# A change to a kernel

A Trainium2 kernel in raw Bass. Each change is traced through the code before it is run; then its result is given, and at the end why.

## The inputs

From the reference program:

~~~python
kernel_name = 'mk_sandwich_d1_jaxref_r2_48c96b'
~~~

The reference program's inputs, by name, type and shape:

~~~text
L0_attn_r: float32 [8, 2048, 512]
L0_attn_B_re: float32 [64]
L0_attn_B_im: float32 [64]
L0_attn_C_re: float32 [512, 64]
L0_attn_C_im: float32 [512, 64]
L0_attn_P_re: float32 [64]
L0_attn_P_im: float32 [64]
L0_attn_Q_re: float32 [64]
L0_attn_Q_im: float32 [64]
L0_attn_diag_re: float32 [64]
L0_attn_diag_im: float32 [64]
L0_attn_step: float32 [1]
L0_attn_D: float32 [1]
L0_ffn_wf: float32 [512, 512]
L0_ffn_uf: float32 [512, 512]
L0_ffn_bf: float32 [512]
L0_ffn_wi: float32 [512, 512]
L0_ffn_ui: float32 [512, 512]
L0_ffn_bi: float32 [512]
L0_ffn_wc: float32 [512, 512]
L0_ffn_uc: float32 [512, 512]
L0_ffn_bc: float32 [512]
L0_ffn_wo: float32 [512, 512]
L0_ffn_uo: float32 [512, 512]
L0_ffn_bo: float32 [512]
L0_ffn_in_c: float32 [512]
~~~

## The kernel

This version passes the check below. Parts that the changes do not touch are left out, as marked.

~~~python
import math
import numpy as np
import concourse.bass as bass
from concourse import mybir
from contextlib import ExitStack
F32 = mybir.dt.float32
F16 = mybir.dt.float16
I32 = mybir.dt.int32
ALU = mybir.AluOpType
ACT = mybir.ActivationFunctionType
AX = mybir.AxisListType
L, B, H, N = 2048, 8, 512, 64
NK = 16
G = 32
NG = H // G
EPS = 1e-5
WORDS = 53000
# ... lines 18 to 23 left out
SM_COS = SM_BO + 512
SM_SIN = SM_COS + 16
SM_ID = SM_SIN + 16
SM_DM = SM_ID + 128
SM_ONE = SM_DM + 64
# ... lines 29 to 34 left out
class Queue:
    def __init__(self):
        self.items = []
    def add(self, fn, wait=(), inc=None, by=1):
        self.items.append((fn, list(wait), inc, by))
        if inc is None:
            return None
        inc.n += by
        return (inc, inc.n)
    def hold(self, wait):
        self.items.append((None, list(wait), None, 0))
    def play(self, eng):
        seen = {}
        for fn, wait, inc, by in self.items:
            for t in wait:
# ... lines 50 to 52 left out
                if seen.get(s, 0) < v:
                    eng.wait_ge(s.handle, v)
# ... lines 55 to 58 left out
            if inc is not None:
                ins.then_inc(inc.handle, by)
def s4_lstm_program(nc, x, xr, xg, wts, cst, small, four, out):
    ctx = ExitStack()
    with ctx:
        big = ctx.enter_context(nc.sbuf_tensor("big", [128, WORDS], F32))
        bank = [ctx.enter_context(nc.psum_tensor(f"bank{i}", [128, 512], F32)) for i in range(8)]
        kpad = nc.dram_tensor("kpad", (H, 256), F32, kind="Internal")
        yd = nc.dram_tensor("yd", (NG, 128, NK, B, G), F32, kind="Internal").ap()
        wd = nc.dram_tensor("wd", (8, 128, 2, 4, 512), F16, kind="Internal").ap()
        pe, act, dve, pool, sp = (Queue() for _ in range(5))
        sems = []
        def sem(name):
            s = Sem(ctx.enter_context(nc.semaphore(name)))
            sems.append(s)
            return s
        top = [0]
        def take(n):
            a = top[0]
            top[0] += n
            assert top[0] <= WORDS, top[0]
            return big[:, a:a + n]
        def copy(e, o, i):
            return e.tensor_copy(o, i)
        def bc(ap, n):
            return ap.unsqueeze(2).to_broadcast([128, ap.shape[1], n])
        def bm(ap, n):
            return ap.unsqueeze(1).to_broadcast([128, n, ap.shape[1]])
        sm = take(SM_END)
        invS = take(4)
        ident = sm[:, SM_ID:SM_ID + 128]
        one = sm[:, SM_ONE:SM_ONE + 128]
        mhalf = sm[:, SM_MH:SM_MH + 1]
        s_sm = sem("s_sm")
        t_sm = sp.add(lambda e: e.dma_start(sm, small), inc=s_sm, by=16)
        keep = top[0]
        Cst = take(512)
        Ak = take(7 * 128).rearrange("p (k n) -> p k n", k=7)
        RT = take(128)
        Gm = take(128)
        mv = take(256).rearrange("p (t s) -> p t s", s=2)
        M, T, u, X, Y = [None] * 2, [None] * 2, [None] * 3, [None] * 2, [None] * 2
        def chans(n):
            return take(n * 256).rearrange("p (k h b) -> p k h b", k=n, h=G)
# ... lines 103 to 112 stand in the diff
        mx = take(8)
        scl = take(16).rearrange("p (r n) -> p r n", r=2)
        top[0] = conv0
        s_cst, s_four, s_kp = sem("s_cst"), sem("s_four"), sem("s_kp")
        s_dv, s_pl, s_ac, s_pe = sem("s_dv"), sem("s_pl"), sem("s_ac"), sem("s_pe")
        s_x = [sem(f"s_x{i}") for i in range(3)]
# ... lines 119 to 131 stand in the diff
        waste = take(512)
        xv = xr.rearrange("b k s h -> k s b h")
        t_x, t_stat = {}, {}
        def load_x(k):
# ... lines 136 to 143 stand in the diff
        def P(fn, *wait):
            return pool.add(fn, wait=[(s_pl, s_pl.n), *wait], inc=s_pl)
        def tt(o, a, b, op):
            return lambda e: e.tensor_tensor(o, a, b, op)
        def ts(o, a, s1, op0, s2=None, op1=None):
            if op1 is None:
                return lambda e: e.tensor_scalar(o, a, s1, None, op0)
            return lambda e: e.tensor_scalar(o, a, s1, s2, op0, op1)
        PB = sm[:, SM_PB:SM_PB + 520].rearrange("p (r n) -> p r n", r=8)
        Lr, Li, Br, Bi, Pr, Pi, Qr, Qi = (PB[:, r, :] for r in range(8))
        rr = [rowt[:, r, :] for r in range(24)]
        col = lambda r: r[:, 64:65]
        row = lambda r: r[:, 0:64]
        cosl = sm[:, SM_COS:SM_COS + 16]
        sinl = sm[:, SM_SIN:SM_SIN + 16]
        dmod = sm[:, SM_DM:SM_DM + 64]
        MUL, ADD, SUB = ALU.mult, ALU.add, ALU.subtract
# ... lines 161 to 169 left out
        HPr, HPi, HQr, HQi, LHr, LHi, QBr, QBi, QPr, QPi, Tr, Ti = rr[7:19]
# ... lines 171 to 179 left out
        def cmul(E_, orr, oi, ar, ai, br_, bi_, w1, w2):
            E_(tt(w1, ar, br_, MUL))
            E_(tt(w2, ai, bi_, MUL))
            E_(tt(orr, w1, w2, SUB))
            E_(tt(w1, ar, bi_, MUL))
            E_(tt(w2, ai, br_, MUL))
            return E_(tt(oi, w1, w2, ADD))
# ... lines 187 to 220 left out
        D(ts(w2, dmod, sg[7], MUL))
        D(tt(ei, w2, w1, SUB))
        E0 = EE[0][:, 0, :]
        D(lambda e: copy(e, E0[0:64, 0:64], er[0:64, :]))
        D(lambda e: e.tensor_scalar(E0[0:64, 64:128], ei[0:64, :], -1.0, None, MUL))
# ... lines 226 to 249 stand in the diff
            t = D(tt(dr, bc(cosl, 64), bm(nLr, 16), MUL))
            t = A(lambda e: e.activation(q1, dr, ACT.Square), t)
            D(tt(q2, bc(cosl, 64), bm(row(Li), 16), MUL))
            t2_ = D(tt(di, bc(s2, 64), q2, SUB))
            t = A(lambda e: e.activation(q3, di, ACT.Square), t2_)
            freq["sq"] = t
        def rec():
# ... lines 257 to 279 stand in the diff
            D(tt(n1, n1, n2, ADD))
            D(lambda e: e.reciprocal(n1, n1))
            D(tt(n2, k10r, k11r, MUL))
            D(tt(n3, k10i, k11i, MUL))
            D(tt(n2, n2, n3, ADD))
            D(tt(kr, n2, n1, MUL))
            D(tt(n2, k10i, k11r, MUL))
# ... lines 287 to 326 stand in the diff
        NB = 5
        t_aggr, t_mv = {}, {}
        def stats(k):
            i = k % 2
            for b in range(NB):
                t = dve.add(lambda e, b=b: e.bn_stats(st6[:, i, b, :], xt[k % 3][:, b, :]), wait=[t_x[k], t_aggr.get(k - 2)], inc=s_dv)
            for b in range(NB, 8):
                A(lambda e, b=b: e.activation(waste, xt[k % 3][:, b, :], ACT.Copy, accum_out=sums[:, i, 0, b - NB:b - NB + 1]), t_x[k])
            A(lambda e: e.activation(sums[:, i, 1, 0:8 - NB], sums[:, i, 0, 0:8 - NB], ACT.Copy, scale=-1.0 / H))
            A(lambda e: e.activation(mvk[:, k, NB:8, 0], sums[:, i, 0, 0:8 - NB], ACT.Copy, scale=1.0 / H))
            for b in range(NB, 8):
                ta = A(lambda e, b=b: e.activation(waste, xt[k % 3][:, b, :], ACT.Square, bias=sums[:, i, 1, b - NB:b - NB + 1],
                                                   accum_out=sums[:, i, 2, b - NB:b - NB + 1]))
            t_stat[k] = [t, ta]
            ta = A(lambda e: e.activation(mvk[:, k, NB:8, 1], sums[:, i, 2, 0:8 - NB], ACT.Copy, scale=1.0 / H))
            for b in range(NB):
# ... lines 343 to 377 stand in the diff
                VW(ts(invS[:, g:g + 1], scl[:, 0, g:g + 1], 2.0 ** -13, MUL))
                t_w[g, "s"] = VW(lambda e: e.reciprocal(scl[:, 1, g:g + 1], invS[:, g:g + 1]))
            def cut():
# ... lines 381 to 392 stand in the diff
        s_un, s_st, s_xe, s_mm, s_me, s_cv, s_gl, s_u0 = (sem(n) for n in ("s_un", "s_st", "s_xe", "s_mm", "s_me", "s_cv", "s_gl", "s_n0"))
        t_u, t_un, t_T, t_cv, t_gl, t_xe, t_me, t_y = {}, {}, {}, {}, {}, {}, {}, {}
# ... lines 395 to 401 stand in the diff
            src = bass.AP(kpad, g * G * 256, [[1, 128], [256, G], [1, 128]])
            t_T[g] = sp.add(lambda e: e.dma_start(T[g % 2], src), wait=[*w, freq["kp"]], inc=s_T[g % 2], by=16)
# ... lines 404 to 412 stand in the diff
        def state(g, k):
# ... lines 414 to 424 stand in the diff
        def outm(g, i):
            k, h0, h1 = pieces[i]
            n = n_mm[0]
            n_mm[0] += 1
            Mg = M[g % 2]
            w = 1 if k < 0 else 2 ** k
            lo = 0 if k < 0 else w
            o = bM[n % 2][:, 0:(h1 - h0) * w].rearrange("p (h t) -> p h t", t=w)
            if k < 0:
# ... lines 434 to 440 stand in the diff
        def conv(g, j):
# ... lines 442 to 448 stand in the diff
                t_cv.setdefault(g, []).append(t)
            if j % 2:
                h0 = 2 * j - 2
                w = [t] + ([t_y[g - 2]] if g >= 2 else [])
                oy = Y[g % 2].rearrange("p k b h -> p (k b) h")[:, :, h0:h0 + 4]
                t_cb[n_bank[0]] = t_gl[g] = act.add(
                    lambda e: e.activation(oy, bk[:, :].rearrange("p (h c) -> p c h", h=4), ACT.Gelu), wait=w, inc=s_gl)
                n_bank[0] += 1
# ... lines 457 to 516 stand in the diff
        inv = [invS[:, g:g + 1] for g in range(4)]
        bias = sm[:, SM_BIAS:SM_BIAS + 12].rearrange("p (g m) -> p g m", g=3)
        in_c = sm[:, SM_INC:SM_INC + 4]
        bo = sm[:, SM_BO:SM_BO + 512]
        bG = [(bank[0], bank[1]), (bank[2], bank[3])]
        bT, bH = bank[4:6], bank[6:8]
        s_xl = [sem(f"s_xl{i}") for i in range(R1)]
        s_yl = [sem(f"s_yl{i}") for i in range(2)]
        s_o = [sem(f"s_o{i}") for i in range(2)]
        (s_pr, s_tp, s_hi, s_lo, s_gm, s_ga, s_c, s_b0, s_hm, s_hd, s_th, s_hv, s_rs) = (
            sem(n) for n in ("s_pr", "s_tp", "s_hi", "s_lo", "s_gm", "s_ga", "s_c", "s_b0", "s_hm", "s_hd", "s_th", "s_hv", "s_rs"))
        t_xl, t_yl, t_x1, t_x2, t_tp, t_hi, t_lo, t_y2 = {}, {}, {}, {}, {}, {}, {}, {}
        t_h, t_hres = {}, {}
        n_t = [0]
        t_tb = {}
        def load_unit(q):
            j = q // 4
# ... lines 534 to 544 stand in the diff
            return pool.add(tt(v, v, mhalf, ALU.pow), wait=[t], inc=s_rs)
        t_r1, t_r2 = {}, {}
        def V1(fn, *w):
            return dve.add(fn, wait=[(s_pr, s_pr.n), *w], inc=s_pr)
        def prep_stat(q, c, bi, n):
            st, k = stt_[n % 4], 2 * q + c
            V1(lambda e: e.bn_stats(st[:, 0:6], yt[k % 2][:, :, bi, :]), t_yl[k], t_r2.get(n - 4))
            t_r1[n] = rsqrt(st[:, 7:8], V1(lambda e: e.bn_aggr(st[:, 6:8], st[:, 0:6])))
        def prep_add(q, c, bi, n):
            i, k, st, x2k = 2 * q + bi, 2 * q + c, stt_[n % 4], x2[n % 2]
# ... lines 555 to 560 left out
        def prep_norm(q, c, bi, n):
            i, st = 2 * q + bi, stt_[n % 4]
            t_x2[n] = V1(ts(x2[n % 2], x1[i % R1][:, c, :], st[:, 6:7], SUB, st[:, 7:8], MUL), t_r2[n])
        def prep_turn(q, c, bi, n):
            i = 2 * q + bi
            bk, x2k, dst = bT[n % 2], x2[n % 2], x2T[i % R]
            for kt in range(4):
                t = pe.add(lambda e, kt=kt: e.transpose(bk[:, kt * 128:(kt + 1) * 128], x2k[:, kt * 128:(kt + 1) * 128], ident),
                           wait=[t_x2[n], t_lo.get(n - 2)], inc=s_tp if kt == 3 else None)
# ... lines 570 to 572 left out
            th = act.add(lambda e: e.activation(hi, ps, ACT.Copy), wait=[t, t_h.get(i - R)], inc=s_hi)
            t_lo[n] = t_lo[i, c, "x"] = dve.add(tt(lo, ps, hi, SUB), wait=[th], inc=s_lo)
        parts = [(0, 0), (0, 1), (1, 0)]
        t_c, t_ga, t_cg = {}, {}, {}
        def xpart(i, m):
            src, b = x2T[i % R], i % 8
            bk = bG[m % 2]
            w = [t_lo[i, 0, "x"], t_lo[i, 1, "x"], *t_ga.get((i * 4 + m) - 2, [])]
            for g in range(3):
                o = bk[g // 2][:, (g % 2) * 256:(g % 2) * 256 + 256]
                for n, (kt, (lw, lx)) in enumerate((kt, p) for kt in range(4) for p in parts):
                    last = b == 0 and n == 11
                    t = pe.add(lambda e, g=g, o=o, kt=kt, lw=lw, lx=lx, n=n, last=last: e.matmul(
                        o, W[2 * g][:, lw, kt, m * 128:(m + 1) * 128], src[:, lx, kt, :],
                        start=(n == 0 and g != 1), stop=last, skip_group_check=True),
                        wait=[*w, t_W[2 * g]], inc=s_gm if last else None)
                if b == 0:
                    t_cg[i, m, g] = t
        def cpart(i, m):
            src = cb[(i - 1) % 2]
            bk = bG[m % 2]
            for g in range(3):
                o = bk[g // 2][:, (g % 2) * 256:(g % 2) * 256 + 256]
                for n, (kt, (lw, lx)) in enumerate((kt, p) for kt in range(4) for p in parts):
                    t = pe.add(lambda e, g=g, o=o, kt=kt, lw=lw, lx=lx, n=n: e.matmul(
                        o, W[2 * g + 1][:, lw, kt, m * 128:(m + 1) * 128], src[:, lx, kt, :],
                        start=False, stop=(n == 11), skip_group_check=True),
                        wait=[t_c[i - 1, kt], t_W[2 * g + 1]], inc=s_gm if n == 11 else None)
# ... lines 601 to 622 left out
        t_b0 = None
        def first_bias():
            D2 = lambda fn, *w: dve.add(fn, wait=[(s_b0, s_b0.n), *w], inc=s_b0)
            D2(lambda e: copy(e, inc16[:, 0, :], in_c))
            t = D2(tt(inc16[:, 1, :], in_c, inc16[:, 0, :], SUB))
            for g in range(3):
                for m in range(4):
                    o = bank[6][:, g * 4 + m:g * 4 + m + 1]
                    for n, (kt, (lw, lx)) in enumerate((kt, p) for kt in range(4) for p in parts):
                        tm = pe.add(lambda e, g=g, m=m, o=o, kt=kt, lw=lw, lx=lx, n=n: e.matmul(
                            o, W[2 * g + 1][:, lw, kt, m * 128:(m + 1) * 128], inc16[:, lx, kt:kt + 1], start=(n == 0), stop=(n == 11)),
                            wait=[t, t_W[2 * g + 1]], inc=s_hm if n == 11 else None)
            for g in range(3):
                t = D2(lambda e, g=g: e.scalar_tensor_tensor(bias0[:, g, :], bank[6][:, g * 4:g * 4 + 4], inv[g], bias[:, g, :], MUL, ADD), tm)
            return t
        n_h, n_o = [0], [0]
        t_hb, t_hp, t_ho = {}, {}, {}
        def last_state(j):
            src = cb[(8 * j + 7) % 2]
            for c in range(2):
                n = n_h[0]
                n_h[0] += 1
                bk = bH[n % 2]
                for a, (kt, (lw, lx)) in enumerate((kt, p) for kt in range(4) for p in parts):
                    t = pe.add(lambda e, bk=bk, c=c, a=a, kt=kt, lw=lw, lx=lx: e.matmul(
                        bk[:, :], src[:, lx, kt, c * 128:(c + 1) * 128], W[7][:, lw, kt, :], start=(a == 0), stop=(a == 11)),
                        wait=[t_c[8 * j + 7, kt], t_W[7], t_hb.get(n - 2), t_b0], inc=s_hm if a == 11 else None)
                t_hb[n] = dve.add(lambda e, bk=bk, c=c: e.scalar_tensor_tensor(cu[:, c, :], bk[:, :], inv[3], bo, MUL, ADD), wait=[t], inc=s_hd)
# ... lines 651 to 653 left out
        def head_mm(i, c):
# ... lines 655 to 658 left out
            bk, src, k = bH[n % 2], x2T[i % R], o % 3
            for a, (kt, (lw, lx)) in enumerate((kt, p) for kt in range(4) for p in parts):
                t = pe.add(lambda e, a=a, kt=kt, lw=lw, lx=lx: e.matmul(
                    bk[:, :], src[:, lx, kt, c * 128:(c + 1) * 128], W[6][:, lw, kt, :], start=(a == 0), stop=(a == 11)),
                    wait=[t_W[6], t_hb.get(n - 2)], inc=s_hm if a == 11 else None)
            t_h[i] = t
            t = t_hb[n] = dve.add(lambda e: e.scalar_tensor_tensor(hp[k], bk[:, :], inv[3], cu[:, c, :], MUL, ADD),
                                  wait=[t, (s_hd, s_hd.n), t_hp.get(o - 3)], inc=s_hd)
            t_hp[o, "t"] = act.add(lambda e: e.activation(hp[k], hp[k], ACT.Tanh), wait=[t], inc=s_th)
            return i, c, o
        def head_stat(i, c, n):
            st = sth[n % 3]
            V2(lambda e: e.bn_stats(st[:, 0:6], hp[n % 3]), t_hp[n, "t"])
            t_hp[n, "r"] = rsqrt(st[:, 7:8], V2(lambda e: e.bn_aggr(st[:, 6:8], st[:, 0:6])))
        def head_out(i, c, n):
            j, b, k, st = i // 8, i % 8, n % 2, sth[n % 3]
            t_hp[n] = V2(ts(ho[k], hp[n % 3], st[:, 6:7], SUB, st[:, 7:8], MUL), t_hp[n, "r"], t_ho.get(n - 2))
# ... lines 676 to 697 stand in the diff
                heads.append(head_mm(8 * j + n // 2, n % 2))
            if 1 <= n <= 16:
                head_stat(*heads[-1 if n == 16 else -2])
            if n >= 2:
                head_out(*heads.pop(0))
        for j in range(8):
# ... lines 704 to 717 stand in the diff
                    if b:
                        cpart(i, m)
                    gates(i, m)
# ... lines 721 to 733 left out
        def _(e):
            sp.play(e)
        @block.scalar
        def _(e):
            act.play(e)
        @block.vector
        def _(e):
            dve.play(e)
        @block.gpsimd
        def _(e):
            pool.play(e)
        @block.tensor
        def _(e):
            pe.play(e)
_WN = ["wf", "uf", "wi", "ui", "wc", "uc", "wo", "uo"]
def kernel(**inputs):
# ... lines 750 to 756 left out
    wts = np.ascontiguousarray(np.stack([a[f"L0_ffn_{n}"].T.reshape(4, 128, 512).transpose(1, 0, 2).reshape(128, 2048) for n in _WN]))
    cst = np.ascontiguousarray(np.concatenate([a["L0_attn_C_re"].T, a["L0_attn_C_im"].T], 0))
# ... lines 759 to 786 left out
    for name, arr in (("x", x), ("xr", xr), ("xg", xg), ("wts", wts), ("cst", cst), ("small", small), ("four", four)):
        arrays[name] = arr
        args.append(nc.dram_tensor(name, arr.shape, _mybir.dt.from_np(arr.dtype), kind="ExternalInput").ap())
# ... lines 790 to 793 left out
~~~

## The check

Each version is built for the chip and then run in the instruction-level simulator with its race detector on. The run must end, and the outputs must be finite and agree with the reference within bounds. A version can fail by a data race, a semaphore race, a deadlock, NaN or inf, wrong values, a read of memory that it has not written, or a refusal by the build. The simulator fills memory that was never written with NaN and refuses most reads of bytes that still belong to an earlier tile.

## Change 1, to the kernel above

~~~diff
--- before.py
+++ after.py
@@ -103,10 +103,14 @@
         def cols():
             return take(4096).rearrange("p (h t) -> p h t", h=G)
         w_at = [top[0], top[0] + 4096]
-        M[0], T[0], u[0], X[0] = cols(), cols(), chans(16), chans(15)
+        M[0], T[0], u[0] = cols(), cols(), chans(16)
+        x0_at = top[0]
+        X[0] = chans(15)
+        w_at += [top[0], top[0] + 4096]
+        u[1] = chans(16)
         conv0 = top[0]
-        w_at += [top[0], top[0] + 4096]
-        u[1], u[2], X[1], M[1], T[1] = chans(16), chans(16), chans(15), cols(), cols()
+        u[2], X[1], M[1], T[1] = chans(16), chans(15), cols(), cols()
+        y0_at = top[0]
         Y = [take(4096).rearrange("p (k b h) -> p k b h", k=16, b=8) for _ in range(2)]
         win = take(2048)
         wout = take(2048).bitcast(F16).rearrange("p (l n) -> p l n", l=2)
@@ -119,13 +123,18 @@
         Fo = take(16 * 2 * 128).rearrange("p (k f s) -> p k f s", k=16, f=2)
         xt = [take(4096).rearrange("p (b h) -> p b h", b=8) for _ in range(3)]
         st6 = take(8 * 6 * 2).rearrange("p (i b s) -> p i b s", i=2, b=8)
-        big_t = [take(1024).rearrange("p (k n) -> p k n", k=16) for _ in range(6)]
-        Wri = take(2048).rearrange("p (k n) -> p k n", k=16)
-        Wmi = take(2048).rearrange("p (k n) -> p k n", k=16)
+        q1, q2, q3 = (take(1024).rearrange("p (k n) -> p k n", k=16) for _ in range(3))
+        EL = take(2048).rearrange("p (k n) -> p k n", k=16)
+        KL = take(2048).rearrange("p (k n) -> p k n", k=16)
+        ET = KL
         rowt = take(24 * 65).rearrange("p (r n) -> p r n", r=24)
         kap = take(16 * 16).rearrange("p (r n) -> p r n", r=16)
+        CF = take(4)
+        hc = take(6)
         Er2 = take(256).rearrange("p (a n) -> p a n", a=2)
         EE = [take(256).rearrange("p (a n) -> p a n", a=2) for _ in range(2)]
+        LT = take(512).rearrange("p (a n) -> p a n", a=4)
+        OE = take(512).rearrange("p (a f s) -> p a f s", a=2, f=2)
         V = take(128)
         Ksb = take(1024).rearrange("p (m s) -> p m s", m=4)
         sums = take(32).rearrange("p (i r c) -> p i r c", i=2, r=4)
@@ -136,8 +145,8 @@
             w = t_stat[k - 3] if k >= 3 else []
             t_x[k] = sp.add(lambda e: e.dma_start(xt[k % 3], xv[k]), wait=w, inc=s_x[k % 3], by=16)
         load_x(0)
+        t_cst = sp.add(lambda e: e.dma_start(Cst, cst), inc=s_cst, by=16)
         load_x(1)
-        t_cst = sp.add(lambda e: e.dma_start(Cst, cst), inc=s_cst, by=16)
         t_four = sp.add(lambda e: e.dma_start(Fo, four), inc=s_four, by=16)
         def D(fn, *wait):
             return dve.add(fn, wait=[(s_dv, s_dv.n), *wait], inc=s_dv)
@@ -226,24 +235,44 @@
         D(lambda e: copy(e, E0[64:128, 0:64], ei[64:128, :]))
         t_E = D(lambda e: copy(e, E0[64:128, 64:128], er[64:128, :]))
         t_neg = D(lambda e: e.tensor_scalar(Cst[64:128, :], Cst[64:128, :], -1.0, None, MUL), t_cst)
-        t_tr = pe.add(lambda e: e.transpose(bank[0][:, 0:128], E0, ident), wait=[t_E, t_sm], inc=s_pe)
-        t_ev = D(lambda e: copy(e, EE[0][:, 1, :], bank[0][:, 0:128]), t_tr)
+        t_tr = pe.add(lambda e: e.transpose(bank[4][:, 0:128], E0, ident), wait=[t_E, t_sm], inc=s_pe)
+        t_ev = D(lambda e: copy(e, EE[0][:, 1, :], bank[4][:, 0:128]), t_tr)
+        t_ak = {}
         def square(k):
-            cur, nxt, bk = EE[k % 2], EE[(k + 1) % 2], bank[k % 2]
+            cur, nxt, bk = EE[k % 2], EE[(k + 1) % 2], bank[4 + k % 2]
             pe.add(lambda e: e.matmul(bk[:, 0:128], cur[:, 1, :], cur[:, 0, :], start=True, stop=True),
                    wait=[(s_dv, s_dv.n)])
             t = pe.add(lambda e: e.matmul(bk[:, 128:256], cur[:, 0, :], cur[:, 1, :], start=True, stop=True), inc=s_pe)
-            D(tt(Ak[:, k, :], cur[:, 0, :], ident, ADD))
+            t_ak[k] = D(tt(Ak[:, k, :], cur[:, 0, :], ident, ADD))
             ps = bk[:, 0:256].rearrange("p (a n) -> p a n", a=2)
             D(lambda e: e.scalar_tensor_tensor(nxt, cur, 2.0, ps, MUL, ADD), t)
         squares = [lambda k=k: square(k) for k in range(7)]
-        squares.append(lambda: D(tt(RT, EE[1][:, 1, :], ident, ADD)))
-        dr, di, q1, q2, q3, q4 = big_t
+        squares.append(lambda: t_ak.update(R=D(tt(RT, EE[1][:, 1, :], ident, ADD))))
+        dr, di = EL[:, :, 0:64], EL[:, :, 64:128]
         s2 = kap[:, 1, :]
         nLr = rr[19][:, 0:64]
         freq = {}
         def A(fn, *wait):
             return act.add(fn, wait=[(s_ac, s_ac.n), *wait], inc=s_ac)
+        def factors():
+            cmul(D, QBr, QBi, Qr, Qi, Br, Bi, rr[20], rr[21])
+            cmul(D, QPr, QPi, Qr, Qi, Pr, Pi, rr[20], rr[21])
+            for o_, (wr, wi) in enumerate(((QBr, QBi), (QPr, QPi))):
+                D(lambda e, o_=o_, wr=wr: copy(e, CF[0:64, 2 * o_:2 * o_ + 1], col(wr)[0:64]))
+                D(lambda e, o_=o_, wi=wi: copy(e, CF[0:64, 2 * o_ + 1:2 * o_ + 2], col(wi)[0:64]))
+                D(lambda e, o_=o_, wi=wi: copy(e, CF[64:128, 2 * o_:2 * o_ + 1], col(wi)[64:128]))
+                D(lambda e, o_=o_, wr=wr: e.tensor_scalar(CF[64:128, 2 * o_ + 1:2 * o_ + 2], col(wr)[64:128], -1.0, None, MUL))
+            for o_, (wr, wi) in enumerate(((Br, Bi), (Pr, Pi))):
+                sgn = 1.0 - 2.0 * o_
+                a, b, c = (hc[:, 3 * o_ + r:3 * o_ + r + 1] for r in range(3))
+                D(lambda e, a=a, wr=wr, sgn=sgn: e.tensor_scalar(a[0:64], col(wr)[0:64], sgn, None, MUL))
+                D(lambda e, a=a, wi=wi, sgn=sgn: e.tensor_scalar(a[64:128], col(wi)[64:128], sgn, None, MUL))
+                D(lambda e, b=b, wi=wi, sgn=sgn: e.tensor_scalar(b[0:64], col(wi)[0:64], sgn, None, MUL))
+                D(lambda e, b=b, wr=wr, sgn=sgn: e.tensor_scalar(b[64:128], col(wr)[64:128], -sgn, None, MUL))
+                D(ts(c, b, -1.0, MUL))
+                for f, (p_, q_) in enumerate(((a, b), (c, a))):
+                    D(ts(LT[:, 2 * o_ + f, 0:64], dmod, p_, MUL))
+                    D(ts(LT[:, 2 * o_ + f, 64:128], dmod, q_, MUL))
         def denom():
             D(ts(nLr, row(Lr), -1.0, MUL))
             D(ts(s2, sinl, it2, MUL))
@@ -257,23 +286,31 @@
             D(tt(q1, q1, q3, ADD), freq["sq"])
             D(lambda e: e.reciprocal(q1, q1))
             D(tt(dr, dr, q1, MUL))
-            D(tt(di, di, q1, MUL))
-        def sums_of(o_):
-            (wr, wi), (ar, ai) = ((QBr, QBi), (Br, Bi)) if o_ == 0 else ((QPr, QPi), (Pr, Pi))
-            cmul(D, wr, wi, Qr, Qi, ar, ai, rr[20], rr[21])
-            D(tt(q1, dr, bm(row(wr), 16), MUL))
-            D(tt(q2, di, bm(row(wi), 16), MUL))
-            D(tt(q1, q1, q2, ADD))
-            D(tt(q3, dr, bm(row(wi), 16), MUL))
-            D(tt(q4, di, bm(row(wr), 16), MUL))
-            D(tt(q3, q3, q4, SUB))
-            kr, ki = kap[:, 2 + 2 * o_, :], kap[:, 3 + 2 * o_, :]
-            D(lambda e: e.tensor_reduce(kr, q1, AX.X, ADD))
-            D(lambda e: e.tensor_reduce(ki, q3, AX.X, ADD))
+            freq["E"] = D(tt(di, di, q1, MUL))
+        def turn_E():
+            freq["ET"] = []
+            for q in range(4):
+                bk = bank[6 + q % 2]
+                for c in range(4):
+                    t = pe.add(lambda e, q=q, c=c, bk=bk: e.transpose(bk[:, c * 128:(c + 1) * 128], EL[:, 4 * q + c, :], ident),
+                               wait=[freq["E"], *freq["ET"][q - 2:q - 1 if q >= 2 else 0]], inc=s_pe)
+                freq["ET"].append(A(lambda e, q=q, bk=bk: e.activation(
+                    ET[:, 4 * q:4 * q + 4, :], bk[:, :].rearrange("p (k n) -> p k n", k=4), ACT.Copy), t))
+        def inverse(o_, src, ticks):
+            bk = bank[6 + o_]
+            for k in range(16):
+                t = pe.add(lambda e, k=k: e.matmul(bk[:, 0:256], src[:, k, :], Fo[:, k].rearrange("p f s -> p (f s)"), start=(k == 0), stop=(k == 15)),
+                           wait=[*ticks, *freq["ET"], t_four], inc=s_pe if k == 15 else None)
+            freq["O", o_] = A(lambda e: e.activation(OE[:, o_].rearrange("p f s -> p (f s)"), bk[:, 0:256], ACT.Copy), t)
         def kappa():
+            for k in range(16):
+                t = pe.add(lambda e, k=k: e.matmul(bank[7][:, 4 * k:4 * k + 4], ET[:, k, :], CF, start=True, stop=True),
+                           wait=[*freq["ET"], (s_dv, s_dv.n)], inc=s_pe if k == 15 else None)
+            freq["sums"] = t
             k10r, k10i, k11r, k11i, n1, n2, n3, n4, n5, kr, ki = (kap[:, r, :] for r in range(2, 13))
-            for k_ in (k10r, k10i, k11r, k11i):
-                D(tt(k_, k_, cosl, MUL))
+            src = bank[7][:, 0:64].rearrange("p (k c) -> p c k", c=4)
+            for r, k_ in enumerate((k10r, k10i, k11r, k11i)):
+                freq["ksum"] = D(tt(k_, src[:, r, :], cosl, MUL), t)
             D(ts(k11r, k11r, 1.0, ADD))
             D(tt(n1, k11r, k11r, MUL))
             D(tt(n2, k11i, k11i, MUL))
@@ -287,40 +324,29 @@
             D(tt(n3, k10r, k11i, MUL))
             D(tt(n2, n2, n3, SUB))
             D(tt(ki, n2, n1, MUL))
-            D(tt(q1, bc(kr, 64), bm(row(Pr), 16), MUL))
-            D(tt(q2, bc(ki, 64), bm(row(Pi), 16), MUL))
-            D(tt(q1, q1, q2, SUB))
-            D(tt(q1, bm(row(Br), 16), q1, SUB))
-        def kappa2():
+        def kappa_E():
             kr, ki = kap[:, 11, :], kap[:, 12, :]
-            D(tt(q3, bc(ki, 64), bm(row(Pr), 16), MUL))
-            D(tt(q4, bc(kr, 64), bm(row(Pi), 16), MUL))
-            D(tt(q3, q3, q4, ADD))
-            D(tt(q3, bm(row(Bi), 16), q3, SUB))
-            D(tt(q2, q1, dr, MUL))
-            D(tt(q4, q3, di, MUL))
-            t = D(tt(Wri[:, :, 0:64], q2, q4, ADD))
-            A(lambda e: e.activation(Wmi[:, :, 64:128], Wri[:, :, 0:64], ACT.Copy), t)
-        def kappa3():
-            D(tt(q2, q3, dr, MUL))
-            D(tt(q4, q1, di, MUL))
-            t = D(tt(Wri[:, :, 64:128], q2, q4, SUB))
-            freq["W"] = [t, A(lambda e: e.activation(Wmi[:, :, 0:64], Wri[:, :, 64:128], ACT.Copy, scale=-1.0), t)]
-        def times():
-            for k in range(16):
-                pe.add(lambda e, k=k: e.matmul(bank[2][:, 0:128], Wri[:, k, :], Fo[:, k, 0, :], start=(k == 0), stop=False),
-                       wait=[*freq["W"], t_four])
-                t = pe.add(lambda e, k=k: e.matmul(bank[2][:, 0:128], Wmi[:, k, :], Fo[:, k, 1, :], start=False, stop=(k == 15)), inc=s_pe)
-            tv = D(lambda e: copy(e, V, bank[2][:, 0:128]), t)
-            for k in range(16):
-                pe.add(lambda e, k=k: e.matmul(bank[3][:, 0:128], Fo[:, k, 0, :], Wri[:, k, :], start=(k == 0), stop=False))
-                t = pe.add(lambda e, k=k: e.matmul(bank[3][:, 0:128], Fo[:, k, 1, :], Wmi[:, k, :], start=False, stop=(k == 15)), inc=s_pe)
-            D(lambda e: copy(e, Gm, bank[3][:, 0:128]), t)
+            D(tt(q1, bc(kr, 64), dr, MUL))
+            D(tt(q2, bc(ki, 64), di, MUL))
+            D(tt(KL[:, :, 0:64], q1, q2, ADD))
+            D(tt(q1, bc(kr, 64), di, MUL))
+            D(tt(q2, bc(ki, 64), dr, MUL))
+            freq["K"] = D(tt(KL[:, :, 64:128], q1, q2, SUB))
+        def vectors():
+            four_ = [(o_, f) for o_ in range(2) for f in range(2)]
+            for a, (o_, f) in enumerate(four_):
+                t = pe.add(lambda e, a=a, o_=o_, f=f: e.matmul(bank[4][:, 0:128], LT[:, 2 * o_ + f, :], OE[:, o_, f, :], start=(a == 0), stop=(a == 3)),
+                           wait=[(s_dv, s_dv.n), freq["O", 0], freq["O", 1]], inc=s_pe if a == 3 else None)
+            tv = A(lambda e: e.activation(V, bank[4][:, 0:128], ACT.Copy), t)
+            for a, (o_, f) in enumerate(four_):
+                t = pe.add(lambda e, a=a, o_=o_, f=f: e.matmul(bank[5][:, 0:128], OE[:, o_, f, :], LT[:, 2 * o_ + f, :], start=(a == 0), stop=(a == 3)),
+                           inc=s_pe if a == 3 else None)
+            freq["G"] = A(lambda e: e.activation(Gm, bank[5][:, 0:128], ACT.Copy), t)
             for m in range(4):
-                t = pe.add(lambda e, m=m: e.matmul(bank[4][:, m * 128:(m + 1) * 128], Cst[:, m * 128:(m + 1) * 128], V, start=True, stop=True),
-                           wait=[tv, t_neg], inc=s_pe)
+                t = pe.add(lambda e, m=m: e.matmul(bank[6][:, m * 128:(m + 1) * 128], Cst[:, m * 128:(m + 1) * 128], V, start=True, stop=True),
+                           wait=[tv, t_neg], inc=s_pe if m == 3 else None)
             D(lambda e: e.memset(Ksb, 0.0))
-            D(lambda e: copy(e, Ksb[:, :, 127:255], bank[4][:, :].rearrange("p (m s) -> p m s", m=4)), t)
+            D(lambda e: copy(e, Ksb[:, :, 127:255], bank[6][:, :].rearrange("p (m s) -> p m s", m=4)), t)
             t = D(ts(Ksb[:, :, 127:128], Ksb[:, :, 127:128], sm[:, SM_D:SM_D + 1], ADD))
             freq["kp"] = sp.add(lambda e: e.dma_start(kpad.ap().rearrange("(m p) s -> p m s", p=128), Ksb), wait=[t], inc=s_kp, by=16)
         mvk = mv.rearrange("p (k b) s -> p k b s", b=8)
@@ -343,35 +369,26 @@
                 t_aggr[k] = dve.add(lambda e, b=b: e.bn_aggr(mvk[:, k, b, :], st6[:, i, b, :]), wait=[t], inc=s_dv)
             P(ts(mvk[:, k, :, 1], mvk[:, k, :, 1], EPS, ADD), t_aggr[k], ta)
             t_mv[k] = P(tt(mvk[:, k, :, 1], mvk[:, k, :, 1], mhalf.to_broadcast([128, 8]), ALU.pow), t_sm)
-        load_x(2)
-        todo = [lambda: (denom(), squares[0]()), lambda: (rec(), squares[1]()), lambda: (sums_of(0), squares[2]()),
-                lambda: (sums_of(1), squares[3]()), lambda: (kappa(), squares[4]()), lambda: (kappa2(), squares[5]()),
-                lambda: (kappa3(), squares[6](), squares[7]()), lambda: times()]
-        for k in range(16):
-            stats(k)
-            if k + 3 < 16:
-                load_x(k + 3)
-            if 2 <= k < 2 + len(todo):
-                todo[k - 2]()
-        p1_end = [(q, q.n) for q in (s_dv, s_pl, s_ac, s_pe, s_kp, s_four, *s_x)]
         s_w, s_wd, s_wm, s_wp, s_wa, s_wl = (sem(n) for n in ("s_w", "s_wd", "s_wm", "s_wp", "s_wa", "s_wl"))
-        t_w, t_wst = {}, {}
+        t_w, t_wst, p1 = {}, {}, {}
         wbank = bank[7]
         def weight_tasks(n):
             g, i = n // 4, n % 4
             m = 2 * g + i % 2
             def load():
-                t_w[n] = sp.add(lambda e: e.dma_start(win, wts[m]), wait=[t_w[n - 1, "used"]] if n else p1_end, inc=s_w, by=16)
+                t_w[n] = sp.add(lambda e: e.dma_start(win, wts[m]), wait=[t_w[n - 1, "used"]] if n else p1["end"], inc=s_w, by=16)
             VW = lambda fn, *w: dve.add(fn, wait=[(s_wm, s_wm.n), *w], inc=s_wm)
             def most():
                 t_w[n, "used"] = VW(lambda e: e.tensor_reduce(mx[:, 2 + i:3 + i], win, AX.X, ALU.max, apply_absolute_value=True), t_w[n])
             def most2():
-                t = VW(tt(mx[:, 0:1], mx[:, 2:3], mx[:, 3:4], ALU.max))
-                t_w["p"] = pe.add(lambda e: e.transpose(wbank[0:1, 0:128], mx[:, 0:1], ident), wait=[t, t_sm], inc=s_wp)
+                t_w["m"] = VW(tt(mx[:, 0:1], mx[:, 2:3], mx[:, 3:4], ALU.max))
+            def turn():
+                t_w["p"] = pe.add(lambda e: e.transpose(wbank[0:1, 0:128], mx[:, 0:1], ident), wait=[t_w["m"], t_sm], inc=s_wp)
             def most3():
                 VW(lambda e: e.tensor_reduce(mx[0:1, 4:5], wbank[0:1, 0:128], AX.X, ALU.max), t_w["p"])
-                t = VW(ts(mx[0:1, 4:5], mx[0:1, 4:5], 1e-30, ALU.max))
-                t_w["p"] = pe.add(lambda e: e.matmul(wbank[:, 0:1], one[0:1, :], mx[0:1, 4:5], start=True, stop=True), wait=[t], inc=s_wp)
+                t_w["m"] = VW(ts(mx[0:1, 4:5], mx[0:1, 4:5], 1e-30, ALU.max))
+            def spread():
+                t_w["p"] = pe.add(lambda e: e.matmul(wbank[:, 0:1], one[0:1, :], mx[0:1, 4:5], start=True, stop=True), wait=[t_w["m"]], inc=s_wp)
             def most4():
                 VW(lambda e: copy(e, scl[:, 0, g:g + 1], wbank[:, 0:1]), t_w["p"])
                 VW(ts(scl[:, 0, g:g + 1].bitcast(I32), scl[:, 0, g:g + 1].bitcast(I32), 0x7F800000, ALU.bitwise_and))
@@ -381,12 +398,18 @@
                 t = act.add(lambda e: e.activation(win, win, ACT.Copy, scale=scl[:, 1, g:g + 1]), wait=[t_w[n], t_w[g, "s"]], inc=s_wa)
                 t_w["h"] = act.add(lambda e: e.activation(wout[:, 0, :], win, ACT.Copy), wait=[t, t_wst.get("last")], inc=s_wa)
             def cut2():
-                t = pool.add(tt(wout[:, 1, :], win, wout[:, 0, :], SUB), wait=[t_w["h"]], inc=s_wl)
+                t = dve.add(tt(wout[:, 1, :], win, wout[:, 0, :], SUB), wait=[t_w["h"]], inc=s_wl)
                 t_w[n, "used"] = t
                 t_wst[m] = t_wst["last"] = sp.add(lambda e: e.dma_start(wd[m].rearrange("p l k o -> p l (k o)"), wout), wait=[t, t_w["h"]], inc=s_wd, by=16)
             if i < 2:
-                return {1: load, 5: most} | ({8: most2, 10: most3, 12: most4} if i else {})
-            return {1: load, 6: cut, 10: cut2}
+                return [load, most] + ([most2, turn, most3, spread, most4] if i else [])
+            return [load, cut, cut2]
+        def weights_at(i):
+            if i == 1:
+                return dict(zip((-1, 4), weight_tasks(0))) | dict(zip((5, 10, 11, 12, 13, 14, 15), weight_tasks(1)))
+            if 2 <= i < 16:
+                return dict(zip((-1, 7, 8, 9, 10, 11, 12) if i % 4 < 2 else (-1, 6, 11), weight_tasks(i)))
+            return {}
         s_u = [sem(f"s_u{i}") for i in range(3)]
         s_T = [sem(f"s_T{i}") for i in range(2)]
         s_y = [sem(f"s_y{i}") for i in range(2)]
@@ -395,7 +418,7 @@
         bS, bM, bC = bank[0:2], bank[2:4], bank[4:7]
         NC = len(bC)
         def load_u(g):
-            w = [t_cv[g - 3][-1]] if g >= 3 else p1_end if g else []
+            w = [t_cv[g - 3][-1]] if g >= 3 else p1["end"] if g == 2 else []
             t_u[g] = sp.add(lambda e: e.dma_start(u[g % 3], xg[g].rearrange("s (k h b) -> s k h b", k=16, h=G)), wait=w, inc=s_u[g % 3], by=16)
         def load_T(g):
             w = [t_cv[g - 2][-1]] if g >= 2 else []
@@ -404,9 +427,8 @@
         def norm(g, q):
             ug = u[g % 3][:, 4 * q:4 * q + 4]
             st = lambda r: mvk[:, 4 * q:4 * q + 4, :, r].unsqueeze(2).to_broadcast([128, 4, G, 8])
-            eng = dve if g == 0 else pool
-            s_n = s_u0 if g == 0 else s_un
-            t = eng.add(lambda e: e.tensor_tensor(ug, ug, st(0), SUB), wait=[t_u[g], t_mv[15]], inc=s_n)
+            eng, s_n = (dve, s_u0) if g == 0 and q == 3 else (pool, s_un)
+            t = eng.add(lambda e: e.tensor_tensor(ug, ug, st(0), SUB), wait=[t_u[g], t_mv[4 * q + 3]], inc=s_n)
             t_un[g, q] = eng.add(lambda e: e.tensor_tensor(ug, ug, st(1), MUL), wait=[t], inc=s_n)
         n_st, n_mm, n_bank = [0], [0], [0]
         t_sb, t_mb, t_cb = {}, {}, {}
@@ -414,11 +436,11 @@
             n = n_st[0]
             n_st[0] += 1
             o = bS[n % 2][:, 0:256].rearrange("p (h b) -> p h b", h=G)
-            w = [t_un[g, k // 4], t_sb.get(n - 2)]
+            w = [t_un[g, k // 4], t_sb.get(n - 2), freq["G"]]
             ug, Xg = u[g % 3], X[g % 2]
             t = pe.add(lambda e: e.matmul(o, Gm, ug[:, k], start=True, stop=(k == 0)), wait=w, inc=s_st)
             if k:
-                t = pe.add(lambda e: e.matmul(o, RT, Xg[:, k - 1], start=False, stop=True), wait=[t_xe[g, k - 1]], inc=s_st)
+                t = pe.add(lambda e: e.matmul(o, RT, Xg[:, k - 1], start=False, stop=True), wait=[t_xe[g, k - 1], t_ak["R"]], inc=s_st)
             w = [t] + ([t_cv[g - 2][-1]] if g >= 2 else [])
             t_sb[n] = t_xe[g, k] = dve.add(lambda e: copy(e, Xg[:, k], o), wait=w, inc=s_xe)
         pieces = [(-1, 0, G)] + [(k, 0, G) for k in range(5)] + [(5, 0, 16), (5, 16, 32)] + [(6, 8 * i, 8 * i + 8) for i in range(4)]
@@ -434,7 +456,7 @@
                 a, r = Ak[:, 0, :], Cst[:, g * G:(g + 1) * G].unsqueeze(2)
             else:
                 a, r = Ak[:, k, :], Mg[:, h0:h1, 0:w]
-            need = [t_mb.get(n - 2)] + ([t_me[g, k - 1]] if k >= 0 else [])
+            need = [t_mb.get(n - 2), t_neg, t_ak[max(k, 0)]] + ([t_me[g, k - 1]] if k >= 0 else [])
             t = pe.add(lambda e: e.matmul(o, a, r, start=True, stop=True), wait=need, inc=s_mm)
             wt = [t] + ([t_cv[g - 2][-1]] if g >= 2 else [])
             t_mb[n] = t_me[g, k] = dve.add(lambda e: copy(e, Mg[:, h0:h1, lo:lo + w], o), wait=wt, inc=s_me)
@@ -442,7 +464,7 @@
             bk = bC[n_bank[0] % NC]
             for h in (2 * j, 2 * j + 1):
                 q = h % 4
-                w = [t_T[g], t_un[g, 3], t_xe[g, 14], t_me[g, 6]] + ([t_cb.get(n_bank[0] - NC)] if q == 0 else [])
+                w = [t_T[g], *(t_un[g, p] for p in range(4)), t_xe[g, 14], t_me[g, 6]] + ([t_cb.get(n_bank[0] - NC)] if q == 0 else [])
                 o = bk[:, q * 128:(q + 1) * 128].rearrange("p (k b) -> p k b", b=8)
                 pe.add(lambda e, h=h, o=o: e.matmul(o, T[g % 2][:, h, :], u[g % 3][:, :, h, :], start=True, stop=False), wait=w)
                 t = pe.add(lambda e, h=h, o=o: e.matmul(o[:, 1:16], M[g % 2][:, h, :], X[g % 2][:, :, h, :], start=False, stop=True), inc=s_cv)
@@ -457,60 +479,87 @@
             if j == 15:
                 t_y[g] = act.add(lambda e: e.dma_start(yd[g], Y[g % 2]), wait=[t_gl[g]], inc=s_y[g % 2], by=16)
         t_W = {}
+        W = [big[:, w_at[n // 2] + n % 2 * 2048:w_at[n // 2] + n % 2 * 2048 + 2048].bitcast(F16).rearrange("p (l k o) -> p l k o", l=2, k=4)
+             for n in (4, 0, 5, 1, 2, 3, 6, 7)]
+        s_W = [sem(f"s_W{n}") for n in range(8)]
+        def load_W(n, g):
+            t_W[n] = sp.add(lambda e: e.dma_start(W[n], wd[n]), wait=[t_cv[g][-1], t_wst[n]], inc=s_W[n], by=16)
+        load_x(2)
         load_u(0)
+        todo = [lambda: (denom(), squares[0]()), lambda: (rec(), turn_E(), squares[1]()), lambda: (kappa(), squares[2]()),
+                lambda: (inverse(0, EL, [freq["ksum"]]), squares[3]()), lambda: (kappa_E(), squares[4]()), lambda: (inverse(1, KL, [freq["K"]]), squares[5]()),
+                lambda: (vectors(), squares[6](), squares[7]())]
+        factors()
+        for k in range(16):
+            stats(k)
+            if k + 3 < 16:
+                load_x(k + 3)
+            if 1 <= k < 1 + len(todo):
+                todo[k - 1]()
+            if k % 4 == 3:
+                norm(0, k // 4)
+            if k >= 8:
+                for j in range(2 * (k - 8), 2 * (k - 8) + 2):
+                    if j < 12:
+                        state(0, j)
+                        outm(0, j)
+        load_u(1)
         load_T(0)
         for q in range(4):
-            norm(0, q)
-        for i in range(NG + 1):
-            if i == 1:
-                for q in (pe, act, dve, pool):
-                    q.hold(p1_end)
+            norm(1, q)
+        for j in range(12, 15):
+            state(0, j)
+        p1["end"] = [(q, q.n) for q in (s_dv, s_pl, s_ac, s_pe, s_kp, s_four, *s_x)]
+        for q in (pe, act, dve, pool):
+            q.hold(p1["end"])
+        for i in range(1, NG + 1):
+            tasks = weights_at(i)
+            if -1 in tasks:
+                tasks[-1]()
             if i < NG:
                 if i + 1 < NG:
                     load_u(i + 1)
                     for q in range(4):
                         norm(i + 1, q)
-                if i:
-                    load_T(i)
-            else:
-                W = [big[:, w_at[n // 2] + n % 2 * 2048:w_at[n // 2] + n % 2 * 2048 + 2048].bitcast(F16).rearrange("p (l k o) -> p l k o", l=2, k=4)
-                     for n in range(8)]
-                s_W = [sem(f"s_W{n}") for n in range(8)]
-                for n in (0, 2, 4, 1, 3, 5, 6, 7):
-                    t_W[n] = sp.add(lambda e, n=n: e.dma_start(W[n], wd[n]), wait=[t_cv[NG - 2][-1], t_wst["last"]], inc=s_W[n], by=16)
-            tasks = weight_tasks(i) if i < 16 else {}
+                load_T(i)
+            if i == NG - 1:
+                load_W(0, NG - 3)
+                load_W(2, NG - 3)
+            if i == NG:
+                for n in (4, 1):
+                    load_W(n, NG - 2)
             for j in range(16):
                 if i < NG:
                     if j < 15:
                         state(i, j)
                     if j < len(pieces):
                         outm(i, j)
-                if i:
-                    conv(i - 1, j)
+                conv(i - 1, j)
                 if j in tasks:
                     tasks[j]()
+        R, R1 = 11, 12
         now = [(s, s.n) for s in sems if s.n and s not in s_W]
-        for q in (pe, act, dve, pool, sp):
-            q.hold(now)
-        R, R1 = 11, 12
-        free = [(keep, w_at[0]), (w_at[1] + 4096, w_at[2]), (w_at[3] + 4096, WORDS)]
+        now_pe = [(s, v) for s, v in now if s not in (s_sm, s_cst, s_four, s_kp, s_w, s_wd, *s_x, *s_u, *s_T, *s_y)]
+        free = [(y0_at, y0_at + 4096), (x0_at, x0_at + 3840), (keep, w_at[0]), (w_at[1] + 4096, x0_at), (w_at[3] + 4096, y0_at), (y0_at + 4096, WORDS)]
         def take(n):
             for f, (a, b) in enumerate(free):
                 if b - a >= n:
                     free[f] = (a + n, b)
                     return big[:, a:a + n]
             raise AssertionError(free)
-        x2T = [take(1024).bitcast(F16).rearrange("p (l k t) -> p l k t", l=2, k=4) for _ in range(R)]
-        x1 = [take(1024).rearrange("p (c h) -> p c h", c=2) for _ in range(R1)]
+        yt = [take(1024).rearrange("p (g b h) -> p g b h", g=NG, b=2) for _ in range(2)]
+        x2T = [take(1024).bitcast(F16).rearrange("p (l k t) -> p l k t", l=2, k=4) for _ in range(2)]
+        x1 = [take(1024).rearrange("p (c h) -> p c h", c=2) for _ in range(2)]
+        x2 = [take(512) for _ in range(2)]
+        stt_ = [take(8) for _ in range(4)]
+        x2T += [take(1024).bitcast(F16).rearrange("p (l k t) -> p l k t", l=2, k=4) for _ in range(R - 2)]
+        x1 += [take(1024).rearrange("p (c h) -> p c h", c=2) for _ in range(R1 - 2)]
         cf = take(1024).rearrange("p (m t) -> p m t", m=4)
         cb = [take(1024).bitcast(F16).rearrange("p (l m t) -> p l m t", l=2, m=4) for _ in range(2)]
         gt = [take(768).rearrange("p (g t) -> p g t", g=3) for _ in range(2)]
-        yt = [take(1024).rearrange("p (g b h) -> p g b h", g=NG, b=2) for _ in range(2)]
-        x2 = [take(512) for _ in range(2)]
         cu = take(1024).rearrange("p (c o) -> p c o", c=2)
         hp = [take(512) for _ in range(3)]
         ho = [take(512) for _ in range(2)]
-        stt_ = [take(8) for _ in range(4)]
         sth = [take(8) for _ in range(3)]
         bias0 = take(12).rearrange("p (g m) -> p g m", g=3)
         inc16 = take(4).bitcast(F16).rearrange("p (l m) -> p l m", l=2)
@@ -534,11 +583,15 @@
             for i in (2 * q, 2 * q + 1):
                 b = i % 8
                 src = x[b, 256 * j:256 * j + 256, :].rearrange("(c s) h -> s c h", c=2)
-                t_xl[i] = sp.add(lambda e, i=i, src=src: e.dma_start(x1[i % R1], src), wait=[t_hres.get(i - R1)], inc=s_xl[i % R1], by=16)
+                t_xl[i] = sp.add(lambda e, i=i, src=src: e.dma_start(x1[i % R1], src), wait=[t_hres.get(i - R1), t_cv[NG - 2][-1]], inc=s_xl[i % R1], by=16)
         def load_y(q, c):
             j, b0 = q // 4, 2 * (q % 4)
             src = yd[:, :, 2 * j + c, b0:b0 + 2, :].rearrange("g t b h -> t g b h")
             n = 2 * q + c
+            if q == 0:
+                sp.add(lambda e: e.dma_start(yt[n][:, 0:NG - 1], src[:, 0:NG - 1]), wait=[t_y[NG - 3], t_y[NG - 2]], inc=s_yl[n], by=16)
+                t_yl[n] = V1(lambda e: copy(e, yt[n][:, NG - 1], Y[1][:, c, 0:2, :]), t_gl[NG - 1], (s_yl[n], s_yl[n].n))
+                return
             t_yl[n] = sp.add(lambda e: e.dma_start(yt[n % 2], src), wait=[t_y2.get(n - 2)], inc=s_yl[n % 2], by=16)
         def rsqrt(v, tick):
             t = pool.add(ts(v, v, EPS, ADD), wait=[tick], inc=s_rs)
@@ -676,22 +729,35 @@
             t = t_hres[i] = V2(tt(ho[k], ho[k], x1[i % R1][:, c, :], ADD), t_x1[i, c])
             dst = out[b, 256 * j + 128 * c:256 * j + 128 * c + 128, :]
             t_ho[n] = sp.add(lambda e: e.dma_start(dst, ho[k]), wait=[t], inc=s_o[k], by=16)
+        stages = (prep_stat, prep_add, prep_norm, prep_turn)
         def unit_tasks(q):
             turns = [[] for _ in range(8)]
-            stages = (prep_stat, prep_add, prep_norm, prep_turn)
             for at, (c, bi) in zip((0, 1, 3, 4), ((0, 0), (0, 1), (1, 0), (1, 1))):
                 n = n_t[0]
                 n_t[0] += 1
                 for d, f in enumerate(stages):
                     turns[at + d].insert(0, lambda f=f, c=c, bi=bi, n=n: f(q, c, bi, n))
             return [lambda tk=tk: [f() for f in tk] for tk in turns]
+        def first_unit(bi):
+            for f in stages:
+                for c in range(2):
+                    f(0, c, bi, n_t[0] + c)
+            n_t[0] += 2
         NU = 32
+        for q in (act, dve, pool):
+            q.hold([t_y[NG - 3], t_y[NG - 2], t_cv[NG - 2][-1]])
         load_unit(0)
         load_y(0, 0)
         load_y(0, 1)
-        for f in unit_tasks(0):
-            f()
-        t_b0 = first_bias()
+        load_W(3, NG - 2)
+        load_W(5, NG - 2)
+        pe.hold([t_gl[NG - 1]])
+        first_unit(0)
+        pe.hold(now_pe)
+        for q in (act, dve, pool, sp):
+            q.hold(now)
+        load_W(6, NG - 2)
+        load_W(7, NG - 2)
         heads = []
         def head(j, n):
             if n < 16:
@@ -704,14 +770,17 @@
             todo = []
             for b in range(8):
                 i = 8 * j + b
+                xpart(i, 0)
+                xpart(i, 1)
+                if i == 0:
+                    t_b0 = first_bias()
+                    first_unit(1)
                 if b % 2 == 0 and i // 2 + 1 < NU:
                     q = i // 2 + 1
                     load_unit(q)
                     load_y(q, 0)
                     load_y(q, 1)
                     todo = unit_tasks(q)
-                xpart(i, 0)
-                xpart(i, 1)
                 for m in range(4):
                     if m >= 2:
                         xpart(i, m)
~~~

### Trace

1. The hunks, in order.
- Layout: `u[1]` moves below `conv0`. `x0_at`, `y0_at` and four `w_at` regions are named.
- Phase-1 buffers: six `big_t`, `Wri` and `Wmi` become `q1..q3`, `EL`, `KL`/`ET`, `CF`, `hc`, `LT`, `OE`.
- `cst` load moves ahead of `load_x(1)`.
- Squares move to banks 4/5. `turn_E`, `inverse`, `kappa`, `vectors` use banks 4 to 7; `factors` and `kappa_E` use none.
- Weight tasks become lists placed by `weights_at`; `cut2` moves to DVE.
- `load_u`, `norm`, `state`, `outm`, `conv` have their waits changed. Group 0 interleaves with phase 1.
- `load_W` issues early. The free list is reordered. The first `yt` is partly copied from `Y[1]`.
- The first unit is split, and holds differ per queue.

2. Phase-1 space. The seen buffers from `conv0` sum to 4096+12288+96+3072+4096+1560+256+10+256+512+512+512+128+1024+32+512 = 28962 words. Below `conv0` lie `SM_END`+4+1920+20224. The assert needs `SM_END` ≤ 1890 words. The printed slices account for about 1402 words (520+12+4+512+16+16+128+64+128+1+1), leaving room.

3. Late space, first fit, in words. Y0's 4096 takes `yt` and two `x2T`. X0's 3840 takes two `x1`, `x2`, `stt_`, leaving 736. The `keep` gap's 1920 takes one `x2T`, u0's 4096 takes four, and the middle 12032 takes four `x2T` and seven `x1`, leaving 768. The last range is 10628−`SM_END`. It takes three `x1`, `cf`, `cb`, `cu`, two `hp`, two `ho`: 9216. The two `gt` fit 896 and 768, and one `hp` fits 736. So `SM_END` ≤ 1412 words (5648 bytes) is needed against about 1402 seen (5608 bytes). The constants of lines 18 to 23 and 29 to 34 are left out, so a few unseen columns remain a small risk of an assertion.

4. `turn_E` slices. For q=0 and 1 `freq["ET"][q-2:0]` is empty; q=2 gives [0:1], q=3 gives [1:2]. Bank 6 at q=2 therefore waits for the ACT read from q=0, and bank 7 likewise. `freq["E"]` covers both halves of `EL`.

5. Does `KL`, an alias of `ET`, get overwritten while PE reads it? The `kappa` matmuls read `ET`, and the first `D(tt(k_, src..), t)` waits for k=15. `kappa_E` writes `KL` later on the same `s_dv` chain. `inverse(1, KL, [freq["K"]])` waits for that write, and bank 7's DVE read precedes `freq["K"]`. No overlap is left. `inverse(0)` on bank 6 waits for all of `ET`.

6. `vectors` on banks. Bank 4 waits `(s_dv, s_dv.n)` after `squares[5]`, which covers both the bank 4 and bank 5 reads. Bank 6 waits `tv`, issued after `freq["O", 0]`. `squares[6]` returns to bank 4 and waits `s_dv`, whose last entries read bank 6 after PE ticks that waited for `tv`. The ACT read of bank 4 is therefore ordered before the PE write. Bank 5's ACT read is next met by conv after `q.hold(p1["end"])`.

7. Algebra. The old sum is (dr − i·di)(w), and `CF` columns [wr; wi] and [wi; −wr] give the same pair. For B, f=0: `a`=[Br;Bi] gives Br·dr+Bi·di, and `b`=[Bi;−Br] gives Bi·dr−Br·di; f=1 uses −b and a. These equal the old `Wri` and `Wmi`. For P, `KL` holds kr·dr+ki·di and kr·di−ki·dr, which is κE in the same form, with `sgn` −1. `Gm` swaps the operands, giving the transpose. `col` must repeat for partitions 64 to 127; `E0[64:128]` already takes such rows from `er`, so the values agree.

8. Operands. `kappa` reads PSUM once per DVE instruction. `CF` and `hc` halves have one tensor input with start partition equal to the output's. `cut2` on DVE reads two SBUF tensors, both from partition 0. No two-input quadrant mismatch arises.

9. Group 0 within phase 1. At k=8, `state(0,0)` and `outm(0,0)` run. `t_un[0,0]` was set at k=3; `freq["G"]`, `t_ak[6]` and `t_ak["R"]` at k=7. At k=13, j=10 and 11 need `t_un[0,2]`, set at k=11. States 12 to 14 follow `norm(0,3)`. Banks 0 to 3 are free of phase-1 work, and M0, X0, u0, T0, u1 all lie below `conv0`. Because q=3 uses another semaphore, `conv` lists all four `t_un`.

10. Overlaid buffers at i=1. `tasks[-1]` and `load_u(2)` put `p1["end"]` on sp before `load_T(1)`, which itself waits only for kpad. Sp blocks in order, so T1 is safe. The other four queues hold.

11. Weight order. i=1: load0 at −1, most0 at 4, load1 at 5, most1 at 10, then 11 to 15. i=2: cut at 6, cut2 at 11. i=4: load, most; i=5: seven entries. Each `load` finds `t_w[n-1,"used"]` already set. `cut2` waits `h`, and `h` waited for the last store, so `wout` is not overwritten early.

12. `load_W`. W[0] and W[2] lie in u1, last used by group 13, and wait `t_cv[13]`. W[4], W[5] lie in T0, W[1], W[3] in M0, W[6], W[7] in u2; all wait `t_cv[14]`. Group 15 uses M1, T1, u0, X1. Each also waits `t_wst[n]`.

13. First unit. `x1[0..1]`, `x2`, `stt_` lie in X0 and wait for conv 14. `yt` and `x2T[0..1]` lie in Y0 behind `t_y[14]`; the yd read also waits `t_y[13]`. `Y[1][:, c, 0:2, :]` matches chunk 2j+c for j=0 and waits `t_gl[15]`. Banks 4/5 are behind `pe.hold([t_gl[NG - 1]])`, banks 0 to 3 and 7 behind `now_pe`.

14. Are Y1's bytes overwritten before the copy reads them? `now` lacks `s_pr`. The copies read words 0 to 63 and 256 to 319, inside `x1[9]` only. That buffer is loaded at q=4, after sp has waited on `t_y2` in `load_y(1, ·)`, which follows use of `yt`. `cf` starts 3072 words in, so it misses those bytes. The body of `prep_add`, which sets `t_y2`, is left out.

15. Cycles. DVE's bias step needs PE, which needs W[1], W[3], W[5]; those loads stand on sp before its hold. `first_unit(1)` precedes `load_y(1,·)`, so `t_y2` is complete. `t_b0` is set before `gates`. No cycle appears.

16. Weighing. No certain fault was met. The riskiest new access is the `Y[1]` copy, closed by `t_gl[NG - 1]` and the later `t_y2` wait. What remains is the tight late allocation and the left-out bodies. The forecast is a pass.

Verdict before the run: it passes the check (chance of passing: 82 in 100).

### Result

The version passed the check.

## Why change 1 passed

A near version failed with a data race:

~~~text
RaceCondition: Single-core race (core 0)
READ(big) without proper synchronization with prior op WRITE(big) that updates s_yl0 to 32, but this READ only waited on s_yl0 >= 16. The prior op is SDMA packets on HWDGE queue of SP (qSPDynamicHW) engines 0,1,2,3,4,5,6,7,8,9,10,11,12,13,14,15 (#90 on engine 0).
Prior Instruction I-244 :  SP DMACopy wait:S[s_pr]>=7 out=[dt.float32@big_set+39679:[[53000, 128], [64, 16], [1, 64]]] in=[dt.float32@yd_set+64:[[4096, 128], [524288, 16], [1, 64]]] queue=qSPDynamicHW mode=Copy oob_is_err=True cce_op=AluOpType.bypass single_packet=False ant_dge_precooked=True  update:S[s_yl0]+=16
[cut]
~~~

From that version to this one:

~~~diff
--- before.py
+++ after.py
@@ -771,4 +771,9 @@
             for b in range(8):
                 i = 8 * j + b
+                xpart(i, 0)
+                xpart(i, 1)
+                if i == 0:
+                    t_b0 = first_bias()
+                    first_unit(1)
                 if b % 2 == 0 and i // 2 + 1 < NU:
                     q = i // 2 + 1
@@ -777,9 +782,4 @@
                     load_y(q, 1)
                     todo = unit_tasks(q)
-                xpart(i, 0)
-                xpart(i, 1)
-                if i == 0:
-                    t_b0 = first_bias()
-                    first_unit(1)
                 for m in range(4):
                     if m >= 2:
~~~

It was easiest to break at the refill of `yt[0]` and `yt[1]`. `load_y(1, c)` writes `yt[n % 2]` and waits only for `t_y2.get(n - 2)`, looked up when the instruction is added. The first unit is split: `first_unit(0)` uses batch row 0 and `first_unit(1)` row 1 of the same buffers. Here `first_unit(1)` stands before `load_y(q, 0)`, so the tick found is the one row 1 leaves.

In the near version the refill stood first. Its message shows `wait:S[s_pr]>=7`. On `s_pr` the two copies out of `Y[1]` give 2, the two `prep_stat` calls of row 0 give 6, and 7 fits the `prep_add` of `c` = 0, row 0. `yd_set+64` is `b0` = 2 times `G` = 32, so the write is `load_y(1, 0)`, the second increment on `s_yl0`. The blamed read is likely row 1's `bn_stats` of `yt[0]`, which had waited only for 16.

The deciding rule comes from the code and the message: a DMA refill of a buffer that compute engines read must wait for the last read of each. The body of `prep_add`, which sets `t_y2`, is left out. What a chip does with either order is not run.

The trace in hindsight. The forecast was right. Step 15 decided it: "`first_unit(1)` precedes `load_y(1,·)`, so `t_y2` is complete", the very order in which the near version differs. Step 16 ranked the `Y[1]` copy as riskiest instead, though it cited the same `t_y2` wait.

Steps 14 and 15 rest on the left-out body of `prep_add`; steps 2 and 3 on left-out constants. The space doubt is settled: `y0_at` is `SM_END` + 38276, and the message's 39679 for `yt[0]` gives `SM_END` = 1403, below the 1412 that step 3 allows. That leaves 9 words.

To carry over. When a unit of work is split around a prefetch whose wait is looked up in a dictionary at the moment of issue, check that every reader of the old buffer has been issued, and has stored its tick, before the refill is added.
